# A change to a kernel

A Trainium2 kernel in raw Bass. Each change is traced through the code before it is run; then its result is given, and at the end why.

## The inputs

From the reference program:

~~~python
kernel_name = 'mk_xattn_seq_d2_seqx_r4_954af4'
~~~

The reference program's inputs, by name, type and shape:

~~~text
x: float32 [16, 256, 512]
ctx_2048: float32 [16, 256, 512]
mask_1x1xSxS2_fc1: float32 [1, 1, 256, 256]
mask_Bx1xSxS2_ff1: float32 [16, 1, 256, 256]
L0_xattn_ln1_s: float32 [512]
L0_xattn_ln1_b: float32 [512]
L0_xattn_w_qkv: float32 [512, 1536]
L0_xattn_b_qkv: float32 [1536]
L0_xattn_w_ao: float32 [512, 512]
L0_xattn_b_ao: float32 [512]
L0_xattn_ln2_s: float32 [512]
L0_xattn_ln2_b: float32 [512]
L0_xattn_w_q: float32 [512, 512]
L0_xattn_b_q: float32 [512]
L0_xattn_w_kv: float32 [512, 1024]
L0_xattn_b_kv: float32 [1024]
L0_xattn_w_co: float32 [512, 512]
L0_xattn_b_co: float32 [512]
L0_xattn_ln3_s: float32 [512]
L0_xattn_ln3_b: float32 [512]
L0_xattn_w1: float32 [512, 2048]
L0_xattn_b1: float32 [2048]
L0_xattn_w2: float32 [2048, 512]
L0_xattn_b2: float32 [512]
L1_xattn_ln1_w: float32 [512]
L1_xattn_ln1_b: float32 [512]
L1_xattn_ln2_w: float32 [512]
L1_xattn_ln2_b: float32 [512]
L1_xattn_maa_x: float32 [512]
L1_xattn_maa_w: float32 [512]
L1_xattn_maa_k: float32 [512]
L1_xattn_maa_v: float32 [512]
L1_xattn_maa_r: float32 [512]
L1_xattn_maa_g: float32 [512]
L1_xattn_maa_w1: float32 [512, 160]
L1_xattn_maa_w2: float32 [5, 32, 512]
L1_xattn_time_decay: float32 [512]
L1_xattn_decay_w1: float32 [512, 64]
L1_xattn_decay_w2: float32 [64, 512]
L1_xattn_faaaa: float32 [32, 16, 1]
L1_xattn_Wr: float32 [512, 512]
L1_xattn_Wk: float32 [512, 512]
L1_xattn_Wv: float32 [512, 512]
L1_xattn_Wg: float32 [512, 512]
L1_xattn_Wo: float32 [512, 512]
L1_xattn_gn_w: float32 [512]
L1_xattn_gn_b: float32 [512]
L1_xattn_fmaa_k: float32 [512]
L1_xattn_fmaa_r: float32 [512]
L1_xattn_fWk: float32 [512, 512]
L1_xattn_fWr: float32 [512, 512]
L1_xattn_fWv: float32 [512, 512]
~~~

## The kernel

This version passes the check below. Parts that the changes do not touch are left out, as marked.

~~~python
from contextlib import ExitStack
import numpy as np
from concourse import mybir
F32 = mybir.dt.float32
F32R = mybir.dt.float32r
ALU = mybir.AluOpType
ACT = mybir.ActivationFunctionType
AX = mybir.AxisListType.X
P = 128
B, T, C = 16, 256, 512
KC = C // P
TC = T // P
# ... lines 13 to 61 left out
def layernorm_stats(nc, x, stats, mv, ve):
    for tc in range(TC):
        nc.vector.bn_stats(stats[:, tc, :], x[:, tc, :])
    nc.vector.drain()
    for tc in range(TC):
        nc.vector.bn_aggr(mv[:, tc, :], stats[:, tc, :])
    nc.vector.drain()
    return nc.vector.tensor_scalar(ve[:, :], mv[:, :, 1], EPS, None, ALU.add)
def layernorm_apply(nc, x, mv, rstd, xhat):
    for tc in range(TC):
        last = nc.vector.tensor_scalar(xhat[:, tc, :], x[:, tc, :], mv[:, tc, 0:1], rstd[:, tc:tc + 1],
                                       ALU.subtract, ALU.mult)
    return last
def attention_phase(nc, d, w, dsem, cross):
# ... lines 76 to 88 left out
    with ExitStack() as ctx:
        def sb(name, *shape, dtype=F32):
            return ctx.enter_context(nc.sbuf_tensor(tag + name, list(shape), dtype))
        def split(name, *shape):
            return sb(name + "_high", *shape, dtype=F32R), sb(name + "_low", *shape, dtype=F32R)
        def sem(name):
            return ctx.enter_context(nc.semaphore(tag + name))
# ... lines 96 to 168 left out
        with nc.Block() as block:
            @block.sync
            def _(sp):
# ... lines 172 to 188 left out
                def stack_up(split, pair):
                    sp.wait_ge(qk_split, split)
                    for g in range(HPC):
                        for slot, pick in enumerate(SLOTS):
                            sp.dma_start(
                                stack[slot * HD:(slot + 1) * HD, :, g, 2 * pair:2 * pair + 2, :]
                                .rearrange("p s i t -> p s (i t)").bitcast(F32),
                                parts_qk[g * HD:(g + 1) * HD, pair, pick, :, :]
# ... lines 197 to 237 left out
            def _(pool):
                nc.gpsimd.memset(w["neghalf"][:, :], -0.5)
                nc.gpsimd.drain()
                pool.wait_ge(row_loaded, 16)
                def body(k, parts):
                    for n in range(NH):
                        if n == 1 and "lag" in parts:
                            pool.wait_ge(xb_loaded, 16 * k)
                            nc.gpsimd.tensor_tensor(xb[:, :, :], xb[:, :, :],
                                                    row_out[:, :].unsqueeze(1).to_broadcast([P, TC, C]),
                                                    ALU.add).then_inc(xb_ready, 1)
                        kk, h = behind(k, n, 1)
                        if ("lag" if n < 1 else "attn") in parts:
                            pool.wait_ge(rsum_ready, head(kk, h))
                            nc.gpsimd.tensor_tensor(prob[:, h % 4, :, :], prob[:, h % 4, :, :],
                                                    rsums[:, h, :].unsqueeze(2).to_broadcast([P, TC, T]),
                                                    ALU.mult).then_inc(prob_ready, 1)
# ... lines 255 to 260 left out
            def _(act):
# ... lines 262 to 268 left out
                def move(k, name):
# ... lines 270 to 275 left out
                    elif name[:-1] == "lnT":
                        act.wait_ge(filled, units.filled(k + 1, name))
                        for a in range(2):
                            nc.scalar.activation(lnT[:, 2 * i + a, :], two[:, a, :], ACT.Identity,
                                                 bias=col(w["cols"], ln_b, 2 * i + a),
                                                 scale=col(w["cols"], ln_s, 2 * i + a))
                        nc.scalar.drain()
# ... lines 283 to 296 left out
                def body(k, parts):
                    for n in range(NH):
                        if "attn" in parts:
                            act.wait_ge(t_ready, head(k, n))
                            for tc in range(TC):
                                op = nc.scalar.activation(prob[:, n % 4, tc, :], t[:, n % 2, tc, :], ACT.Exp,
                                                          bias=tmin[:, n, tc:tc + 1], scale=-1.0,
# ... lines 304 to 312 left out
                        for name in FILLS.get(n, []):
# ... lines 314 to 317 left out
                            else:
                                nc.scalar.drain()
# ... lines 320 to 322 left out
            def _(dve):
# ... lines 324 to 329 left out
                def take_mask(k):
                    nc.vector.drain()
                    dve.wait_ge(mask_loaded, 16 * k + 16)
                    nc.vector.tensor_copy(mask[:, :, :], mask_in[:, :, :])
                    nc.vector.tensor_scalar(mneg[:, :, :], mask_in[:, :, :], -10000.0, 10000.0, ALU.mult, ALU.add)
                    nc.vector.drain()
# ... lines 336 to 338 left out
                def move(k, name, parts):
                    if name in ("v0", "v1"):
                        return
                    if PART_OF[name] not in parts:
                        if units.reader(name) == "dve":
                            nc.vector.drain()
# ... lines 345 to 357 left out
                    elif name[:-1] == "out":
# ... lines 359 to 362 left out
                        nc.vector.tensor_tensor(x_out[:, i, :], u, xb[:, i, :], ALU.add).then_inc(emptied["dve"], 1)
                        if i == 1:
                            nc.vector.drain()
                            dve.sem_inc(out_ready, 1)
                    else:
# ... lines 368 to 373 left out
                        nc.vector.scalar_tensor_tensor(low, u[:, 0:T], col(w["cols"], bias, i), high, ALU.add,
                                                       ALU.subtract).then_inc(emptied["dve"], 1)
                        if name in QK:
                            nc.vector.drain()
                            dve.sem_inc(qk_split, 1)
                def body(k, parts):
                    if cross and "attn" in parts:
                        take_mask(k)
                    for n in range(NH):
                        if "attn" in parts:
# ... lines 384 to 386 left out
                            nc.vector.scalar_tensor_tensor(ps_s[:, n % 2, :, :], ps_s[:, n % 2, :, :], -SCALE,
                                                           mask[:, :, :], ALU.mult, ALU.mult)
                            nc.vector.drain()
                            for tc in range(TC):
                                op = nc.vector.tensor_tensor_reduce(
                                    out=t[:, n % 2, tc, :], in0=ps_s[:, n % 2, tc, :], in1=mneg[:, tc, :], scale=1.0, scalar=3.0e38,
                                    op0=ALU.add, op1=ALU.min, accum_out=tmin[:, n, tc:tc + 1])
# ... lines 394 to 410 left out
            def _(pe):
# ... lines 412 to 462 left out
                def body(k, parts):
                    for n in range(NH):
# ... lines 465 to 484 left out
                        for name in FILLS.get(n, []):
# ... lines 486 to 489 left out
                            else:
                                nc.tensor.drain()
                                pe.sem_inc(filled, 1)
                iterations(pe, body)
def phase_b(nc, d, w, dsem):
    with ExitStack() as ctx:
        def sb(name, *shape, dtype=F32):
            return ctx.enter_context(nc.sbuf_tensor("b_" + name, list(shape), dtype))
        def split(name, *shape):
            return sb(name + "_high", *shape, dtype=F32R), sb(name + "_low", *shape, dtype=F32R)
        def sem(name):
            return ctx.enter_context(nc.semaphore("b_" + name))
# ... lines 502 to 533 left out
        pieces = [(w1_d[:, c, half * HALF:(half + 1) * HALF], [x[:, c, half * HALF:(half + 1) * HALF] for x in w1_parts])
                  for half in range(2) for c in range(KC)]
# ... lines 536 to 541 left out
        with nc.Block() as block:
# ... lines 543 to 565 left out
            def _(pool):
# ... lines 567 to 571 left out
                with pool.Fori(0, B - 1) as it:
                    pool.wait_ge(x_loaded, 32 * it + 48)
                    nc.gpsimd.tensor_tensor(xb[:, :, :], xb[:, :, :],
                                            row_b2[:, :].unsqueeze(1).to_broadcast([P, TC, C]),
                                            ALU.add).then_inc(xb_ready, 1)
                    inverse_deviation(it + 2)
                pool.wait_ge(x_loaded, 32 * B)
                nc.gpsimd.tensor_tensor(xb[:, :, :], xb[:, :, :],
                                        row_b2[:, :].unsqueeze(1).to_broadcast([P, TC, C]),
                                        ALU.add).then_inc(xb_ready, 1)
            @block.scalar
            def _(act):
# ... lines 584 to 591 left out
                def take_lnT(it):
                    for a in range(2):
                        name = f"lnT{a}"
                        act.wait_ge(filled, units.filled(it + 1, name))
                        for c in range(2):
                            nc.scalar.activation(lnT[:, 2 * a + c, :], halves(name)[:, c, :], ACT.Identity,
                                                 bias=col(w["cols"], "ln3_b", 2 * a + c),
                                                 scale=col(w["cols"], "ln3_s", 2 * a + c))
                        nc.scalar.drain()
                        nc.scalar.copy(ln_parts[0][:, 2 * a:2 * a + 2, :],
                                       lnT[:, 2 * a:2 * a + 2, :]).then_inc(emptied["act"], 1)
                def item(it, last):
                    for i in range(NU + 2):
# ... lines 605 to 614 left out
                        if 1 <= i <= NU:
                            act.wait_ge(inner_ready, it * NU + i)
                            s = hh[:, (i - 1) % 4, :, :]
                            nc.scalar.activation(s, s, ACT.Tanh, scale=GELU_A).then_inc(tanh_ready, 1)
# ... lines 619 to 632 left out
            def _(dve):
# ... lines 634 to 649 left out
                def gelu(it):
                    for i in range(NU + 2):
                        if i < NU:
                            dve.wait_ge(emptied["act"], units.emptied(it + 1, f"up{i}"))
                            s = hh[:, i % 4, :, :]
                            nc.vector.tensor_scalar(s, s, GELU_B, 1.0, ALU.mult, ALU.add)
                            nc.vector.drain()
                            nc.vector.tensor_tensor(s, s, h[:, i % 4, :, :], ALU.mult).then_inc(inner_ready, 1)
                        if 1 <= i <= NU:
                            j = i - 1
                            nc.vector.drain()
                            dve.wait_ge(tanh_ready, it * NU + i)
                            nc.vector.scalar_tensor_tensor(act2[:, j % 2, :, :], hh[:, j % 4, :, :], 1.0,
                                                           h[:, j % 4, :, :], ALU.add, ALU.mult).then_inc(gelu_ready, 1)
# ... lines 664 to 668 left out
                def item(it, last):
# ... lines 670 to 672 left out
                    for tc in range(TC):
# ... lines 674 to 678 left out
                        nc.vector.scalar_tensor_tensor(x4[:, tc, :], ps[:, units.unit(name), :], 0.5, xb[:, tc, :],
                                                       ALU.mult, ALU.add).then_inc(emptied["dve"], 1)
                        if tc == 0 and not last:
                            split_lnT(it)
                    nc.vector.drain()
# ... lines 684 to 692 left out
            def _(pe):
# ... lines 694 to 713 left out
                def item(it, last):
# ... lines 715 to 724 left out
                    for tc in range(TC):
                        if tc == 1:
                            if last:
                                nc.tensor.drain()
# ... lines 729 to 740 left out
                nc.tensor.drain()
# ... lines 742 to 746 left out
def phase_c(nc, d, out, w, dsem):
# ... lines 748 to 754 left out
    PART_OF = {"g1": "wkv", "xaT0": "norm", "xaT1": "norm", "t": "norm"}
    PART_OF.update({n + i: "back" for n in ("y", "zT", "o", "xcT", "kk", "rr", "kv") for i in "01"})
    def reader_of(name):
        return "dve" if name[:-1] in DVE_READS else "act"
    order = [name for n in range(RS) for piece in FILLS[n] for name in piece]
    units = Units([(name, i % 4, reader_of(name)) for i, name in enumerate(order)])
    def part_of(name):
        return PART_OF.get(name, "front")
    with ExitStack() as ctx:
        def sb(name, *shape, dtype=F32):
            return ctx.enter_context(nc.sbuf_tensor("c_" + name, list(shape), dtype))
        def sem(name):
            return ctx.enter_context(nc.semaphore("c_" + name))
        state1 = sb("state1", P, KC)
        xaT = sb("xaT", P, KC, T + 1)
        sx = sb("sx", P, KC, T)
        xmix = sb("xmix", P, 2, KC, T)
        x_in = xmix[:, 0, :, :].rearrange("p (t a) n -> p t (a n)", t=TC)
        tT = sb("tT", P, 2, T)
        decT = sb("decT", DD, T)
        wT = sb("wT", P, 2, KC, T)
        kT, rT = sb("kT", P, 2, KC, T), sb("rT", P, 2, KC, T)
        vhl = sb("vhl", P, 2, 2, KC, T, dtype=F32R)
        vlow = sb("vlow", P, KC, T)
# ... lines 779 to 785 stand in the diff
        xcT = sb("xcT", P, KC, T + 1)
        yT, rkT, sxc, kkT = b0, b0, b0, b0
        yc, xhat, xk2 = b1, b1, b1
        sq, zT, xr2 = b2, b2, b2
        rrt = vlow
        def by_token(x):
            return x[:, :, :].rearrange("p (t a) n -> p t (a n)", t=TC)
        norm = {n: (sb(n + "_stats", P, TC, 6), sb(n + "_mv", P, TC, 2), sb(n + "_ve", P, TC), sb(n + "_rstd", P, TC),
                    sb(n + "_shift", P, TC)) for n in ("ln1", "ln2")}
        NG = TC * RH
        gvar, grstd, gtmp, neghalf = sb("gvar", P, NG), sb("grstd", P, NG), sb("gtmp", P, NG), sb("neghalf", P, TC)
        PLACES = P // 2 // (P // RS)
        spread = sb("spread", P, PLACES, P, dtype=F32R)
        gather = sb("gather", P, 56)
        same_u = sb("same_u", P, KC, P)
        same_in = sb("same_in", P, P)
        centre = sb("centre", P, P)
        perm = sb("perm", P, 2, P)
        centred = sb("centred", P, 2, P)
        mix2 = sb("mix2", P, NMIX, C)
        w = {**w, **{n: sb(n, P, *shape) for n, shape in WEIGHTS_C.items()}}
        acc = ctx.enter_context(nc.psum_tensor("c_acc", [P, KC, T], F32))
        vb = ctx.enter_context(nc.psum_tensor("c_vb", [P, KC, T], F32))
        ps = ctx.enter_context(nc.psum_tensor("c_ps", [P, 4, 2 * T], F32))
        weights_loaded = {n: sem(n + "_loaded") for n in WEIGHTS_C}
        consts_loaded, mix2_loaded = sem("consts_loaded"), sem("mix2_loaded")
        zeros_ready, consts_ready, centre_ready, centred_filled, centred_ready = (
            sem("zeros_ready"), sem("consts_ready"), sem("centre_ready"), sem("centred_filled"), sem("centred_ready"))
        wv_ready, fwv_ready = sem("wv_ready"), sem("fwv_ready")
        x_loaded, x5_loaded, s0_loaded, out_stored = sem("x_loaded"), sem("x5_loaded"), sem("s0_loaded"), sem("out_stored")
        filled = sem("filled")
        emptied = {"act": sem("emptied_act"), "dve": sem("emptied_dve")}
        stats_ready = {n: sem(n + "_stats_ready") for n in norm}
        rstd_ready = {n: sem(n + "_rstd_ready") for n in norm}
        xhat_ready = {n: sem(n + "_xhat_ready") for n in norm}
        sx_ready, xxx_scaled, xxx_ready = sem("sx_ready"), sem("xxx_scaled"), sem("xxx_ready")
        xj_ready, r_ready, rk_ready, vh_ready, vl_ready = (
# ... lines 823 to 829 stand in the diff
        sxc_ready, scaled2, mixed2, kk_ready = sem("sxc_ready"), sem("scaled2"), sem("mixed2"), sem("kk_ready")
        gated_ready, out_ready = sem("gated_ready"), sem("out_ready")
        x_d = d["x4"].rearrange("b (c p) n -> b p c n", p=P)
        out_d = out.rearrange("b (c p) n -> b p c n", p=P)
        def unit(name):
            return ps[:, units.unit(name), :]
        def channels(name):
            return unit(name).rearrange("p (c n) -> p c n", c=2)
        def pair(x, i):
            return x[:, 2 * i:2 * i + 2, :]
        def flat(x):
            return x.rearrange("p c n -> p (c n)")
        def step(k, n):
            return k * RS + (n + 1)
        def half(k, n, i):
            return k * 2 * RS + (2 * n + i + 1)
        def first(k):
            return isinstance(k, int) and k == 0
        def after_front(k):
            return isinstance(k, int) and k >= B - 1
        def before(k, start):
            return isinstance(k, int) and k < start
        def iterations(engine, body):
            body(-2, ("norm",), 0)
            body(-1, ("front", "norm"), 1)
            body(0, ("wkv", "front", "norm"), 0)
            with engine.Fori(1, B - 3, 2) as k:
                body(k, ("wkv", "back", "front", "norm"), 1)
                body(k + 1, ("wkv", "back", "front", "norm"), 0)
            body(B - 3, ("wkv", "back", "front", "norm"), 1)
            body(B - 2, ("wkv", "back", "front"), 0)
            body(B - 1, ("wkv", "back"), 1)
            body(B, ("back",), 0)
        with nc.Block() as block:
            @block.sync
            def _(sp):
# ... lines 866 to 869 left out
                def load_s0(s, par):
                    sp.dma_start(s0[:, par, :, :], d["s0"][s]).then_inc(s0_loaded, 16)
# ... lines 872 to 904 left out
                def body(k, parts, par):
                    if "back" in parts:
                        sp.wait_ge(out_stored, 16 * k)
                        sp.dma_start(x5[:, :, :], x_d[k - 1]).then_inc(x5_loaded, 16)
                        sp.dma_start(state0[:, :], d["state_cols"][k - 1][:, 0, :]).then_inc(x5_loaded, 16)
                    if "front" in parts and not before(k, 0):
                        if not first(k):
                            sp.wait_ge(z_ready, k * RS)
                        load_s0(k + 1, 1 - par)
                    if "norm" in parts and not before(k, -1):
                        sp.wait_ge(filled, units.filled(k + 2, "v1"))
                        load_front(k + 2)
                    if "front" in parts:
                        stack_v(k + 1, 1 - par)
                    if "back" in parts:
                        sp.wait_ge(out_ready, k)
                        sp.dma_start(out_d[k - 1], x5[:, :, :]).then_inc(out_stored, 16)
                iterations(sp, body)
                sp.wait_ge(out_stored, (B + 1) * 16)
            @block.gpsimd
# ... lines 925 to 930 stand in the diff
                pool.sem_inc(zeros_ready, 1)
                def inverse_deviation(name, count):
                    _, mv, ve, rstd, shift = norm[name]
                    pool.wait_ge(stats_ready[name], count)
                    nc.gpsimd.tensor_tensor(rstd[:, :], ve[:, :], neghalf[:, :], ALU.pow)
                    nc.gpsimd.drain()
                    nc.gpsimd.tensor_tensor(shift[:, :], shift[:, :], rstd[:, :], ALU.mult).then_inc(rstd_ready[name], 1)
                def add_xa(k, name):
                    pool.wait_ge(emptied["dve"], units.emptied(k + 2, "m" + name + "1"))
                    xj = xmix[:, (MIX.index(name) + 1) % 2, :, :]
                    nc.gpsimd.tensor_tensor(xj, xj, xaT[:, :, 1:T + 1], ALU.add).then_inc(xj_ready, 1)
                def group_norm(k):
                    pool.wait_ge(gdev_ready, k)
                    nc.gpsimd.tensor_tensor(gtmp[:, :], grstd[:, :], grstd[:, :], ALU.mult)
                    nc.gpsimd.drain()
                    nc.gpsimd.tensor_tensor(gtmp[:, :], gtmp[:, :], gvar[:, :], ALU.mult)
                    nc.gpsimd.drain()
                    nc.gpsimd.tensor_scalar(gtmp[:, :], gtmp[:, :], -0.5, 1.5, ALU.mult, ALU.add)
                    nc.gpsimd.drain()
                    nc.gpsimd.tensor_tensor(grstd[:, :], grstd[:, :], gtmp[:, :], ALU.mult)
                    nc.gpsimd.drain()
                    y = by_token(yc).rearrange("p t (h s) -> p (t h) s", s=RS)
                    nc.gpsimd.tensor_tensor(y, y, grstd[:, :].unsqueeze(2).to_broadcast([P, NG, RS]),
                                            ALU.mult).then_inc(zn_ready, 1)
                def back(k, n, other):
                    if n == 2:
                        group_norm(k)
                    if n == 3:
                        pool.wait_ge(emptied["act"], units.emptied(k + 2, "zT1"))
                        nc.gpsimd.tensor_tensor(zT[:, :, :], zT[:, :, :], g2T[:, other, :, :], ALU.mult).then_inc(g_used, 1)
                    if n == 6:
                        inverse_deviation("ln2", k)
                    if n == 8:
                        pool.wait_ge(emptied["act"], units.emptied(k + 2, "xcT1"))
                        nc.gpsimd.tensor_tensor(sxc[:, :, :], xcT[:, :, 0:T], xcT[:, :, 1:T + 1],
                                                ALU.subtract).then_inc(sxc_ready, 1)
                    for at, x, done in ((9, xk2, 1), (10, xr2, 2)):
                        if n == at:
                            pool.wait_ge(scaled2, 2 * k - 2 + done)
                            nc.gpsimd.tensor_tensor(x[:, :, :], x[:, :, :], xcT[:, :, 1:T + 1], ALU.add).then_inc(mixed2, 1)
                    if n == 15:
                        pool.wait_ge(gated_ready, k)
                        nc.gpsimd.tensor_tensor(x5[:, :, :], x5[:, :, :], by_token(rrt), ALU.add).then_inc(out_ready, 1)
# ... lines 974 to 982 stand in the diff
                        if "front" in parts and n in (0, 1, 4, 5, 7):
                            add_xa(k, MIX[(0, 1, 4, 5, 7).index(n)])
                        if "norm" in parts:
                            if n == 11:
                                inverse_deviation("ln1", k + 3)
                            if n == 12:
                                pool.wait_ge(emptied["act"], units.emptied(k + 2, "xaT1"))
                                nc.gpsimd.tensor_tensor(sx[:, :, :], xaT[:, :, 0:T], xaT[:, :, 1:T + 1],
                                                        ALU.subtract).then_inc(sx_ready, 1)
                            if n == 13:
                                pool.wait_ge(xxx_scaled, k + 3)
                                nc.gpsimd.tensor_tensor(xmix[:, 0, :, :], xmix[:, 0, :, :], xaT[:, :, 1:T + 1],
                                                        ALU.add).then_inc(xxx_ready, 1)
                iterations(pool, body)
            @block.scalar
            def _(act):
                act.wait_ge(consts_loaded, 16)
                act.wait_ge(zeros_ready, 2)
                nc.scalar.copy(gather[:, 24:32], same_in[:, :].rearrange("p (h j) -> p h j", j=RS)[:, :, 0])
                by_place = w["ident"][:, :].rearrange("p (h o i) -> p i o h", o=4, i=4)
# ... lines 1003 to 1007 left out
                for c in range(KC):
                    op = nc.scalar.activation(same_u[:, c, :].rearrange("p (j h) -> p j h", j=RS),
                                              same_in[:, :].rearrange("p (h j) -> p j h", j=RS), ACT.Copy,
                                              scale=col(w["cols"], "faaaa", c))
                op.then_inc(consts_ready, 1)
                act.wait_ge(centred_filled, 1)
                nc.scalar.copy(flat(centred), acc[:, 0, :]).then_inc(centred_ready, 1)
                act.sem_inc(emptied["act"], units.per["act"])
                def late_weights():
# ... lines 1017 to 1026 left out
                    nc.scalar.activation(flat(w["fWv"]), flat(w["fWv"]), ACT.Copy, scale=0.5).then_inc(fwv_ready, 1)
                def normalise(name, src, dst):
                    _, _, _, rstd, shift = norm[name]
                    for tc in range(TC):
                        op = nc.scalar.activation(dst[:, tc, :], src[:, tc, :], ACT.Identity, bias=shift[:, tc:tc + 1],
                                                  scale=rstd[:, tc:tc + 1])
                    op.then_inc(xhat_ready[name], 1)
                def affine(name, dst, offset, scale, bias):
                    i = int(name[-1])
                    for c in range(2):
                        op = nc.scalar.activation(dst[:, 2 * i + c, offset:offset + T], channels(name)[:, c, :], ACT.Identity,
                                                  bias=col(w["cols"], bias, 2 * i + c), scale=col(w["cols"], scale, 2 * i + c))
                    return op
                def move(k, name, par):
                    other = 1 - par
# ... lines 1042 to 1045 left out
                    done = emptied["act"]
                    if what == "g":
                        to = par if i else other
                        if i == 0 and not before(k, 1):
                            act.wait_ge(g_used, k)
                        nc.scalar.activation(pair(g2T[:, to, :, :], i), channels(name), ACT.Tanh,
                                             scale=0.5).then_inc(th_ready, 1)
                    elif what == "xaT":
                        if i == 0:
                            act.wait_ge(x_loaded, 32 * k + 96)
                            if not before(k, -1):
                                act.wait_ge(xj_ready, NMIX * k + 2 * NMIX)
                            nc.scalar.copy(xaT[:, :, 0], state1[:, :])
                        affine(name, xaT, 1, "rln1_w", "rln1_b").then_inc(done, 1)
                    elif what == "t":
                        nc.scalar.activation(tT[0:3 * DM, 0, :], unit(name)[0:3 * DM, 0:T], ACT.Tanh)
                        nc.scalar.activation(tT[0:2 * DM, 1, :], unit(name)[0:2 * DM, T:2 * T], ACT.Tanh).then_inc(done, 1)
                    elif name == "dec1":
                        nc.scalar.activation(decT[:, :], unit(name)[0:DD, 0:T], ACT.Tanh).then_inc(done, 1)
                    elif what == "dec2":
# ... lines 1066 to 1077 stand in the diff
                        if i == 0 and not before(k, 1):
                            act.wait_ge(z_ready, k * RS)
                        nc.scalar.copy(pair(rT[:, other, :, :], i), channels(name)).then_inc(r_ready, 1)
                    elif what == "bonus":
                        nc.scalar.copy(pair(bonusT[:, other, :, :], i), channels(name)).then_inc(done, 1)
                    elif what == "v":
                        nc.scalar.copy(pair(vhl[:, other, 0, :, :], i), channels(name)).then_inc(vh_ready, 1)
                    elif what == "y":
                        nc.scalar.copy(by_token(yc)[:, i, :], unit(name))
                        nc.scalar.activation(by_token(sq)[:, i, :], unit(name), ACT.Square, scale=0.25).then_inc(done, 1)
                        if i == 1:
                            nc.scalar.drain()
                            act.sem_inc(sq_ready, 1)
                    elif what == "zT":
                        affine(name, zT, 0, "gn_w", "gn_b").then_inc(done, 1)
                    elif what == "xcT":
                        if i == 0:
                            act.wait_ge(x5_loaded, 32 * k)
                            nc.scalar.copy(xcT[:, :, 0], state0[:, :])
                        affine(name, xcT, 1, "rln2_w", "rln2_b").then_inc(done, 1)
                    elif what == "kk":
                        if i == 0:
                            act.wait_ge(scaled2, 2 * k)
                        nc.scalar.activation(pair(kkT, i), channels(name), ACT.Relu).then_inc(done, 1)
                        nc.scalar.drain()
                        nc.scalar.activation(pair(kkT, i), pair(kkT, i), ACT.Square).then_inc(kk_ready, 1)
                    elif what == "rr":
                        if i == 0 and not after_front(k):
                            act.wait_ge(v_stacked, 32 * k + 64)
                        nc.scalar.activation(by_token(rrt)[:, i, :], unit(name), ACT.Tanh, scale=0.5).then_inc(done, 1)
                def take(k, names, parts, par):
                    for name in names:
                        if part_of(name) in parts:
                            move(k, name, par)
                        elif reader_of(name) == "act":
                            nc.scalar.drain()
                            act.sem_inc(emptied["act"], 1)
                def start_state(k, n, par):
                    if n == 0:
                        act.wait_ge(s0_loaded, 16 * k + 16)
                    if not first(k) or n >= 4:
                        act.wait_ge(summed, k * (RS // 2) + ((n - 4) // 2 + 1))
# ... lines 1120 to 1125 stand in the diff
                            act.wait_ge(gvar_ready, k)
                            nc.scalar.activation(grstd[:, :], gvar[:, :], ACT.Sqrt).then_inc(gsqrt_ready, 1)
                        if n == 8 and "back" in parts:
                            act.wait_ge(rstd_ready["ln2"], k)
                            normalise("ln2", x5, by_token(xhat))
                        if n in (10, 11) and "back" in parts:
                            if n == 10:
                                act.wait_ge(sxc_ready, k)
                            x, mix = ((xk2, "fmaa_k"), (xr2, "fmaa_r"))[n - 10]
                            for c in range(KC):
                                op = nc.scalar.activation(x[:, c, :], sxc[:, c, :], ACT.Copy, scale=col(w["cols"], mix, c))
                            op.then_inc(scaled2, 1)
                        if n == 13 and "norm" in parts:
                            act.wait_ge(rstd_ready["ln1"], k + 3)
                            normalise("ln1", x_in, x_in)
                        if n == 14 and "norm" in parts:
                            act.wait_ge(sx_ready, k + 3)
                            for c in range(KC):
# ... lines 1144 to 1151 stand in the diff
                        late_weights()
                iterations(act, body)
            @block.vector
            def _(dve):
                dve.wait_ge(consts_loaded, 16)
                nc.vector.scalar_tensor_tensor(centre[:, :], same_in[:, :], -1.0 / RS, w["ident"][:, :], ALU.mult, ALU.add)
                low, high = [w["ident"][:, i * 64:(i + 1) * 64].unsqueeze(2).to_broadcast([P, 64, RS]) for i in range(2)]
                nc.vector.tensor_tensor(spread[:, :, :].rearrange("p a (h s) -> p (a h) s", s=RS), low, high, ALU.add)
                nc.vector.drain()
                dve.sem_inc(centre_ready, 1)
                dve.sem_inc(emptied["dve"], units.per["dve"])
                def begin_norm(name, src, tc):
                    stats, mv, ve, _, shift = norm[name]
                    op = nc.vector.bn_stats(stats[:, tc, :], src[:, tc, :])
                    if tc == TC - 1:
                        nc.vector.drain()
                        for c in range(TC):
                            nc.vector.bn_aggr(mv[:, c, :], stats[:, c, :])
                        nc.vector.drain()
                        nc.vector.tensor_scalar(ve[:, :], mv[:, :, 1], EPS, None, ALU.add)
                        op = nc.vector.tensor_scalar(shift[:, :], mv[:, :, 0], -1.0, None, ALU.mult)
                        op.then_inc(stats_ready[name], 1)
                def read(k, name, par):
                    other = 1 - par
                    what, i = name[:-1], int(name[-1])
                    u, done = channels(name), emptied["dve"]
                    if what in ("mw", "mk", "mr", "mv", "mg"):
                        dve.wait_ge(filled, units.filled(k + 2, name))
                        slot = (MIX.index(what[1]) + 1) % 2
                        nc.vector.tensor_tensor(pair(xmix[:, slot, :, :], i), u, pair(sx, i), ALU.mult).then_inc(done, 1)
                    elif what == "g":
                        to = g2T[:, par if i else other, :, :]
                        dve.wait_ge(th_ready, 2 * k + (2 if i else 3))
                        nc.vector.scalar_tensor_tensor(pair(to, i), pair(to, i), 1.0, u, ALU.add, ALU.mult).then_inc(done, 1)
                    elif what == "r":
                        dve.wait_ge(r_ready, 2 * k + (3 + i))
                        nc.vector.tensor_tensor(pair(rkT, i), u, pair(kT[:, other, :, :], i), ALU.mult).then_inc(done, 1)
                        nc.vector.drain()
                        dve.sem_inc(rk_ready, 1)
                    elif what == "v":
                        dve.wait_ge(vh_ready, 2 * k + (3 + i))
                        dve.wait_ge(emptied["act"], units.emptied(k + 2, "bonus1"))
                        nc.vector.tensor_tensor(pair(vlow, i).bitcast(F32R), u, pair(vhl[:, other, 0, :, :], i), ALU.subtract)
                        nc.vector.tensor_tensor(pair(bonusT[:, other, :, :], i), u, pair(bonusT[:, other, :, :], i),
                                                ALU.mult).then_inc(done, 1)
                        nc.vector.drain()
                        dve.sem_inc(vl_ready, 1)
                    elif what == "o":
# ... lines 1200 to 1202 left out
                        nc.vector.scalar_tensor_tensor(x5[:, i, :], unit(name), 0.5, x5[:, i, :], ALU.mult,
                                                       ALU.add).then_inc(done, 1)
                        nc.vector.drain()
                        begin_norm("ln2", x5, i)
                    else:
                        if i == 0:
                            dve.wait_ge(emptied["act"], units.emptied(k + 2, "rr1"))
                        dve.wait_ge(filled, units.filled(k + 2, name))
                        nc.vector.scalar_tensor_tensor(by_token(rrt)[:, i, :], by_token(rrt)[:, i, :], 1.0, unit(name),
                                                       ALU.add, ALU.mult).then_inc(done, 1)
                        if i == 1:
                            nc.vector.drain()
                            dve.sem_inc(gated_ready, 1)
                def take(k, names, parts, par):
                    for name in names:
                        if reader_of(name) == "dve":
                            if part_of(name) in parts:
                                read(k, name, par)
                            else:
                                nc.vector.drain()
# ... lines 1223 to 1239 stand in the diff
                            recur(k, n, 0, par)
                        if n == 1 and "back" in parts:
                            dve.wait_ge(summed, k * (RS // 2))
                            nc.vector.tensor_tensor(yT[:, :, :], acc[:, :, :], bonusT[:, 1 - par, :, :],
                                                    ALU.add).then_inc(acc_read, 1)
                        if n == 2 and "back" in parts:
                            dve.wait_ge(sq_ready, k)
                            nc.vector.reduce_sum(gvar[:, :], by_token(sq).rearrange("p t (h s) -> p (t h) s", s=RS), axis=AX)
                            nc.vector.drain()
                            nc.vector.tensor_scalar(gvar[:, :], gvar[:, :], EPS, None, ALU.add).then_inc(gvar_ready, 1)
                        if n > 0:
                            take(k, FILLS[n - 1][1], parts, par)
                        if "wkv" in parts:
                            recur(k, n, 1, par)
                        if n == 2 and "back" in parts:
                            dve.wait_ge(gsqrt_ready, k)
                            nc.vector.reciprocal(grstd[:, :], grstd[:, :]).then_inc(gdev_ready, 1)
                        take(k, FILLS[n][0], parts, par)
                        if n == 11 and "norm" in parts:
                            dve.wait_ge(x_loaded, 32 * k + 96)
# ... lines 1260 to 1264 left out
            def _(pe):
# ... lines 1266 to 1271 left out
                def weights(name):
                    if name not in loaded:
                        loaded.add(name)
# ... lines 1275 to 1280 left out
                def to_channel_layout(name, src):
                    i = int(name[-1])
                    for a in range(2):
                        op = transposed(channels(name)[:, a, :], src, 2 * i + a)
                    return op
                def project(name, weights, src):
                    i = int(name[-1])
                    for m in (2 * i, 2 * i + 1):
                        for c in range(KC):
                            op = nc.tensor.matmul(channels(name)[:, m - 2 * i, :], weights[:, c, m * P:(m + 1) * P],
# ... lines 1291 to 1298 left out
                def fill(k, name, other):
                    what, i = (name[:-1], int(name[-1])) if name != "t" else (name, 0)
                    u = channels(name)
# ... lines 1302 to 1359 left out
                        op = project(name, weights("fWk"), xk2)
                    elif what == "rr":
                        pe.wait_ge(mixed2, 2 * k)
                        op = project_to_tokens(name, xr2, weights("fWr"))
                    else:
                        pe.wait_ge(kk_ready, 2 * k)
                        pe.wait_ge(fwv_ready, 1)
                        op = project_to_tokens(name, kkT, weights("fWv"))
                    op.then_inc(filled, 1)
                def take(k, names, parts, par):
                    for name in names:
                        reader, value = units.before(k + 2, name)
                        pe.wait_ge(emptied[reader], value)
                        if part_of(name) in parts:
                            fill(k, name, 1 - par)
                        else:
                            nc.tensor.drain()
                            pe.sem_inc(filled, 1)
                def broadcast_v(k, n, i, par):
                    if n == 0 and i == 0:
# ... lines 1380 to 1386 stand in the diff
                def sum_states(k, j):
                    pe.wait_ge(z_ready, step(k, j + 1))
                    if j == 0 and not first(k):
                        pe.wait_ge(acc_read, k)
                    for n in (j, j + 1):
# ... lines 1392 to 1398 stand in the diff
                    for n in range(RS):
                        if "wkv" in parts:
                            broadcast_v(k, n, 0, par)
                        if n % 2 and (n == 1 and "back" in parts or n > 1 and "wkv" in parts):
                            if n == 1:
                                sum_states(k - 1, RS - 2)
                            else:
                                sum_states(k, n - 3)
                        take(k, FILLS[n][0], parts, par)
                        if "wkv" in parts:
                            broadcast_v(k, n, 1, par)
                        take(k, FILLS[n][1], parts, par)
                iterations(pe, body)
WEIGHTS_C = {"maa_w1": (KC, NMIX * DM), "decay_w1": (KC, DD), "decay_w2": (C,), "Wk": (KC, C),
             "Wr": (KC, C), "Wv": (KC, C), "Wg": (KC, C), "Wo": (KC, C), "fWk": (KC, C),
             "fWr": (KC, C), "fWv": (KC, C)}
def build_program(nc, d, out):
    with ExitStack() as ctx:
        def sb(name, *shape):
            return ctx.enter_context(nc.sbuf_tensor("w_" + name, list(shape), F32))
# ... lines 1419 to 1427 left out
def kernel(**inputs):
# ... lines 1429 to 1450 left out
    arrays = {
# ... lines 1452 to 1458 left out
        "s0": state[:, 2:2 + RS].reshape(B, KC, P, RS).transpose(0, 2, 1, 3),
# ... lines 1460 to 1463 left out
        "gather": (np.arange(P + RS - 1)[None, :] == (RS * head + RS - 1)[:, None]).astype(np.float32),
# ... lines 1465 to 1477 left out
~~~

## The check

Each version is built for the chip and then run in the instruction-level simulator with its race detector on. The run must end, and the outputs must be finite and agree with the reference within bounds. A version can fail by a data race, a semaphore race, a deadlock, NaN or inf, wrong values, a read of memory that it has not written, or a refusal by the build. The simulator fills memory that was never written with NaN and refuses most reads of bytes that still belong to an earlier tile.

## Change 1, to the kernel above

~~~diff
--- before.py
+++ after.py
@@ -779,7 +779,7 @@
         bonusT = sb("bonusT", P, 2, KC, T)
         g2T = sb("g2T", P, 2, KC, T)
         s0 = sb("s0", P, 2, KC, RS)
-        S = sb("S", P, 4, KC, T + 1)
+        S = sb("S", P, 4, KC, T)
         b0, b1, b2 = sb("b0", P, KC, T), sb("b1", P, KC, T), sb("b2", P, KC, T)
         x5 = sb("x5", P, TC, C)
         state0 = sb("state0", P, KC)
@@ -823,7 +823,8 @@
             sem("xj_ready"), sem("r_ready"), sem("rk_ready"), sem("vh_ready"), sem("vl_ready"))
         upper_moved, v_stacked = sem("upper_moved"), sem("v_stacked")
         th_ready, g_used = sem("th_ready"), sem("g_used")
-        a0_ready, w_ready, vb_filled, scanned = sem("a0_ready"), sem("w_ready"), sem("vb_filled"), sem("scanned")
+        a0_ready, w_ready, vb_filled, vb_read = sem("a0_ready"), sem("w_ready"), sem("vb_filled"), sem("vb_read")
+        scanned = sem("scanned")
         z_ready, summed, acc_read = sem("z_ready"), sem("summed"), sem("acc_read")
         sq_ready, gvar_ready, gsqrt_ready, gdev_ready, zn_ready = (
             sem("sq_ready"), sem("gvar_ready"), sem("gsqrt_ready"), sem("gdev_ready"), sem("zn_ready"))
@@ -925,6 +926,7 @@
             def _(pool):
                 nc.gpsimd.memset(mix2[:, :, :], 0.0).then_inc(zeros_ready, 1)
                 nc.gpsimd.memset(tT[:, :, :], 1.0)
+                nc.gpsimd.memset(wT[:, :, :, 0], 0.0)
                 nc.gpsimd.memset(neghalf[:, :], -0.5)
                 nc.gpsimd.memset(gather[:, :], 0.0)
                 nc.gpsimd.drain()
@@ -974,9 +976,8 @@
                 def body(k, parts, par):
                     for n in range(RS):
                         if "wkv" in parts:
-                            pool.wait_ge(a0_ready, step(k, n))
                             pool.wait_ge(scanned, half(k, n, 1))
-                            nc.gpsimd.tensor_tensor(S[:, n % 4, :, 0:T], S[:, n % 4, :, 0:T], rT[:, par, :, :],
+                            nc.gpsimd.tensor_tensor(S[:, n % 4, :, :], S[:, n % 4, :, :], rT[:, par, :, :],
                                                     ALU.mult).then_inc(z_ready, 1)
                         if "back" in parts:
                             back(k, n, 1 - par)
@@ -1066,12 +1067,12 @@
                         if i == 0 and not before(k, 1):
                             act.wait_ge(scanned, k * 2 * RS)
                         for c in range(2):
-                            op = nc.scalar.activation(wT[:, other, 2 * i + c, :], channels(name)[:, c, :], ACT.Exp,
+                            op = nc.scalar.activation(wT[:, other, 2 * i + c, 1:T], channels(name)[:, c, 0:T - 1], ACT.Exp,
                                                       bias=col(w["cols"], "time_decay", 2 * i + c))
                         op.then_inc(done, 1)
                         if i == 1:
                             nc.scalar.drain()
-                            nc.scalar.activation(wT[:, other, :, :], wT[:, other, :, :], ACT.Exp, scale=-1.0).then_inc(w_ready, 1)
+                            nc.scalar.activation(wT[:, other, :, 1:T], wT[:, other, :, 1:T], ACT.Exp, scale=-1.0).then_inc(w_ready, 1)
                     elif what == "k":
                         nc.scalar.copy(pair(kT[:, other, :, :], i), channels(name)).then_inc(done, 1)
                     elif what == "r":
@@ -1120,6 +1121,8 @@
                     nc.scalar.copy(S[:, n % 4, :, 0], s0[:, par, :, n]).then_inc(a0_ready, 1)
                 def body(k, parts, par):
                     for n in range(RS):
+                        if "wkv" in parts:
+                            start_state(k, n, par)
                         if n > 0:
                             take(k, FILLS[n - 1][1], parts, par)
                         if n == 2 and "back" in parts:
@@ -1144,8 +1147,6 @@
                                 op = nc.scalar.activation(xmix[:, 0, c, :], sx[:, c, :], ACT.Copy,
                                                           scale=col(w["cols"], "maa_x", c))
                             op.then_inc(xxx_scaled, 1)
-                        if "wkv" in parts:
-                            start_state(k, n, par)
                         take(k, FILLS[n][0], parts, par)
                     take(k, FILLS[RS - 1][1], parts, par)
                     if isinstance(k, int) and k == -2:
@@ -1223,17 +1224,18 @@
                                 dve.sem_inc(emptied["dve"], 1)
                 def recur(k, n, i, par):
                     if n == 0 and i == 0:
-                        dve.wait_ge(s0_loaded, 16 * k + 16)
                         dve.wait_ge(w_ready, k + 1)
-                    dve.wait_ge(vb_filled, half(k, n, i))
-                    nc.vector.tensor_tensor(pair(vb, i), pair(kT[:, par, :, :], i), pair(vb, i), ALU.mult)
-                    nc.vector.drain()
                     if i == 0 and (not first(k) or n >= 4):
                         dve.wait_ge(summed, k * (RS // 2) + ((n - 4) // 2 + 1))
-                    for c in (2 * i, 2 * i + 1):
-                        op = nc.vector.tensor_tensor_scan(S[:, n % 4, c, 1:T + 1], wT[:, par, c, :], vb[:, c, :],
-                                                          s0[:, par, c, n:n + 1], ALU.mult, ALU.add)
-                    op.then_inc(scanned, 1)
+                    dve.wait_ge(vb_filled, half(k, n, i))
+                    s = S[:, n % 4, 2 * i:2 * i + 2, :]
+                    nc.vector.tensor_tensor(s[:, :, 1:T], pair(kT[:, par, :, 0:T - 1], i), pair(vb, i)[:, :, 0:T - 1],
+                                            ALU.mult).then_inc(vb_read, 1)
+                    nc.vector.drain()
+                    if i == 0:
+                        dve.wait_ge(a0_ready, step(k, n))
+                    nc.vector.tensor_tensor_scan(flat(s), flat(wT[:, par, 2 * i:2 * i + 2, :]), flat(s), 0.0, ALU.mult,
+                                                 ALU.add).then_inc(scanned, 1)
                 def body(k, parts, par):
                     for n in range(RS):
                         if "wkv" in parts:
@@ -1380,7 +1382,7 @@
                         pe.wait_ge(v_stacked, 32 * k + 32)
                         pe.wait_ge(upper_moved, 16 * k + 16)
                     if not first(k) or n > 0:
-                        pe.wait_ge(scanned, half(k, n - 1, i))
+                        pe.wait_ge(vb_read, half(k, n - 1, i))
                     place, slab = n % 2 * 4 + n // 4, (n % 4 // 2 + i) % 2
                     nc.tensor.matmul(pair(vb, i), spread[:, place, :], pair(vhl[:, par, slab, :, :], i),
                                      start=True, stop=True).then_inc(vb_filled, 1)
@@ -1392,7 +1394,7 @@
                         for i in range(2):
                             tile, o = (n + 2 * i) % 4, n // 4
                             op = nc.tensor.matmul(pair(acc, i)[32 * tile:32 * tile + 32, :, :],
-                                                  gather[:, 24 - 8 * o:56 - 8 * o], pair(S[:, n % 4, :, 0:T], i),
+                                                  gather[:, 24 - 8 * o:56 - 8 * o], pair(S[:, n % 4, :, :], i),
                                                   start=(o == 0), stop=(o == 3))
                     op.then_inc(summed, 1)
                 def body(k, parts, par):
~~~

### Trace

1. Hunks in order.
- `S` loses its extra column: `[P, 4, KC, T]`, 16 bytes per slot less and 64 bytes in all.
- A semaphore `vb_read` is added.
- Pool gains `memset(wT[:, :, :, 0], 0.0)`.
- Pool's product drops `wait_ge(a0_ready, ...)` and covers all of `S[:, n % 4, :, :]`.
- ACT writes `wT[..., 1:T]` from columns `0:T - 1`, and the second Exp covers `1:T`.
- `start_state` moves to the head of ACT's step n.
- `recur` multiplies `kT` by `vb` into `S` columns 1..255, increments `vb_read`, drains, waits for `a0_ready`, and runs one scan over two joined channel rows with initial 0.0.
- PE's `broadcast_v` waits for `vb_read` instead of `scanned`.
- `sum_states` reads the narrower `S`.

2. Arithmetic. The old scan gave S[t+1] = w[t]·S[t] + k[t]·v[t], starting from s0, with column 0 holding s0. The new arrays hold w'[0] = 0, w'[t] = w[t-1], and s[t] = k[t-1]·v[t-1] with s[0] = s0. The result is S[0] = 0·0 + s0, then S[1] = w[0]·s0 + k[0]v[0], up to S[255] using index 254. Does state leak from channel row c to c+1 through the flattened 512 elements? Element 256 has w' = 0, so it restarts from that row's s0. The old column 256 was never read by Pool or PE. The values agree.

3. Shapes. `kT[:, par, :, 0:T-1]` through `pair` is [P,2,255]; `pair(vb, i)[:, :, 0:T-1]` and `s[:, :, 1:T]` match. With S now T wide, `s` has rows at step 256, so `flat(s)` is one run of 512, as is the `wT` slice. The product has one PSUM input and an SBUF output; the scan has SBUF inputs starting at partition 0. Per the Trainium skill's VectorE page, differing start quadrants are the hazard, and these are equal. The in-place scan reads data1 at the same address it writes, element by element.

4. Who writes `wT[..., 0]`? Pool's memset covers both parities and all KC, followed by `drain` and `sem_inc(zeros_ready, 1)`, which brings the count to 2. ACT waits `zeros_ready, 2` before anything, and its Exp leads to `w_ready`, for which DVE waits `k + 1` at n = 0. The memset is ordered before the scan through ACT. Both Exp passes leave column 0 alone, so it stays 0 and does not become exp(-0) = 1.

5. `wT` reuse. In body k, dec2 waits `scanned` at 32k before writing parity `other`, the one scanned in body k-1. Increments remain one per half: half(k-1,15,1) = 32(k-1)+32 = 32k. That covers the final scan. `kT` reads precede the same increments.

6. `vb` reuse. `vb` is 4 KiB per partition, and each pair is one 2 KiB bank. PE at (k,n,i) waits half(k,n-1,i): for n = 1, i = 0, k = 0 the value is 1, the first product. At n = 0, k = 1, i = 0 it is 31, which is half(0,15,0). For n = 15, i = 1 it is 32k+30. DVE's product is the only reader of that bank and carries the increment itself, so the read is finished before PE writes. DVE no longer writes `vb`. Is a bank collision possible while the scan runs? The scan touches only SBUF, so no.

7. Slot reuse in `S`. DVE now writes columns 1..255 in the product, after the `summed` wait at i = 0, which precedes it. For n = 4, k = 0 the value is 1, meaning sum_states(0,0), states 0 and 1. For n = 6 it is 2. For k = 1, n = 0 it is 8-1 = 7, states 12 and 13; n = 2 needs 8, states 14 and 15. ACT's `start_state` uses the same values. ACT writes column 0 and DVE's product writes 1..255, so they do not overlap in time or space.

8. Scan against ACT's column 0. DVE waits `a0_ready` at step(k,n) = 16k+n+1 before the i = 0 scan; the i = 1 scan follows on the same queue, and the ACT copy covers all four channels. The product-to-scan dependence on DVE has a `drain`; the VectorE page warns that a same-engine read after write is otherwise unsafe. Pool without its `a0_ready` wait still waits half(k,n,1), incremented by a scan issued after that wait. Column 0 is therefore ordered.

9. `s0` reuse. `load_s0(k+1, 1-par)` waits `z_ready` 16k. That comes from Pool after scanned half(k-1,15,1), after DVE passed `a0_ready` for (k-1,15), after ACT's last read of that half. DVE's `s0_loaded` wait is gone, but DVE no longer reads `s0`; ACT waits 16k+16 itself.

10. Deadlock at the new DVE wait. Recur(k,n,0) needs ACT at the head of step n. At n = 2 with "back", ACT waits `gvar_ready`, which DVE makes after recur(k,2,0). `start_state(k,2)` now sits before that wait, so the cycle is absent. At n = 13 and 14 the waits on `rstd_ready` and `sx_ready` also follow `start_state`.

11. Deadlock at `start_state` itself. Step 4 needs PE's sum_states(k,0) at n = 3, issued before FILLS[3]; ACT has already done FILLS[3][0] and skipped nothing PE needs there. Step 14 needs summed 8k+6, hence Pool's product 11; Pool blocks on xaT1 only later in step 12. Step 10 needs product 7, before Pool's xcT1 wait at n = 8. Step 2 in body 1 needs sum_states(0,14) at PE n = 1, whose `z_ready` 16 comes from the previous body. In body 0, steps 0..3 skip the wait. Next body's step 0 needs product 13, issued before Pool waits `xxx_scaled`.

12. ACT items in FILLS[n-1][0] now gate recur n. The `rr` wait on `v_stacked` needs the earlier `v` units, which DVE reads first since `vlow` is shared. The FILLS table and `stack_v` are left out, so exact placement is not confirmed; no printed line closes a cycle.

13. Weighing. The data orders, counts and recurrence all hold, and space shrinks. The riskiest new access is the scan's read of column 0 written by ACT, closed by `dve.wait_ge(a0_ready, step(k, n))`; next is PE's earlier overwrite of `vb`, closed by `vb_read`. The remaining doubt is a cycle through unprinted fill placement, or a builder rule on the scan. The forecast is that the version passes.

Verdict before the run: it passes the check (chance of passing: 88 in 100).

### Result

The version passed the check. It also gave the right result on a Trainium2 chip.

## Why change 1 passed

A near version deadlocked:

~~~text
DeadlockException: Deadlock detected!
simulate(): machine quiescent with 13 timeline(s) still parked — deadlock:
  Core 0: DVE waits for ACT, ACT waits for DVE.
  The program has branches, so an instruction said to be still to come may never run.
  Core 0: DVE is stuck at I-9801 (TensorScalarPtr, kernel.py:1237): c_a0_ready (Sem236) is 18 and must be >= 19. ACT I-8501 (TensorCopy, kernel.py:1121) adds 1 on each pass of its loop, and ACT is stuck in that loop at I-8525; 79 more instructions would add to it.
  Core 0: ACT is stuck at I-8525 (Activation, kernel.py:1128): c_gvar_ready (Sem245) is 0 and mus
~~~

From that version to this one:

~~~diff
--- before.py
+++ after.py
@@ -1122,4 +1122,6 @@
                 def body(k, parts, par):
                     for n in range(RS):
+                        if "wkv" in parts:
+                            start_state(k, n, par)
                         if n > 0:
                             take(k, FILLS[n - 1][1], parts, par)
@@ -1146,6 +1148,4 @@
                                                           scale=col(w["cols"], "maa_x", c))
                             op.then_inc(xxx_scaled, 1)
-                        if "wkv" in parts:
-                            start_state(k, n, par)
                         take(k, FILLS[n][0], parts, par)
                     take(k, FILLS[RS - 1][1], parts, par)
~~~

The weak point is the new DVE wait `dve.wait_ge(a0_ready, step(k, n))` inside `recur`. In DVE's step n = 2, `recur(k, n, 0, par)` stands before the code that ends in `.then_inc(gvar_ready, 1)`. ACT's step n = 2 holds `act.wait_ge(gvar_ready, k)`. ACT must therefore issue `start_state` ahead of that wait, and the passing version does so at the head of the step.

The near version had it after. At k = 1, n = 2, `step` gives 16 + 3 = 19. The message shows DVE with `c_a0_ready` at 18 needing 19, and ACT stuck with `c_gvar_ready` at 0, whose next increment lies behind DVE's wait. Moving those two lines is the whole difference. k = 1 is the first body holding both "wkv" and "back". The kernel before the change also had the late placement. There DVE's scan took `s0[:, par, c, n:n + 1]` directly and never waited for `a0_ready`, which protected it.

The rule comes from the code and the message: each queue runs in order, so a producer may not sit behind a wait that its consumer satisfies only later, behind its own wait for that producer.

The data path also holds. `wT[:, :, :, 0]` is zero, so the joined scan restarts at each channel row, and `vb_read` covers the only read of `vb`.

The trace in hindsight. Step 10 decided it: it placed `start_state(k,2)` before the `gvar_ready` wait and found that cycle absent, which is the near version's deadlock.

Step 7 is false in "do not overlap in time or space". ACT's copy to column 0 and DVE's i = 0 product wait for the same `summed` value, and nothing orders one against the other, so they may run together. Only the bytes differ, column 0 against columns 1 to 255.

The other numbers recount, among them 31, 32k+30, 7, 8 and 8k+6. Step 12 rests on the left-out FILLS table and `stack_v`, and its words on the `v` units are a guess. The completed run settles its doubt about a cycle and step 13's doubt about a builder rule on the scan.

To carry over. When a change makes one engine wait for a semaphore that another engine increments, compare both engines' program order within the same step. The increment must stand before any wait of its own engine that the newly waiting engine satisfies only later.
